# A change to a kernel

A Trainium2 kernel in Tile for eight cores. Each change is traced through the code before it is run; then its result is given, and at the end why.

## The inputs

From the reference program:

~~~python
kernel_name = 'mk_xattn_ffn_d1_seqx_r8_8b2222'
~~~

The reference program's inputs, by name, type and shape, before any split over the cores:

~~~text
x: bfloat16 [8, 128, 128]
ctx_1024: bfloat16 [8, 120, 128]
L0_xattn_Wq: bfloat16 [128, 128]
L0_xattn_bq: bfloat16 [128]
L0_xattn_Wk: bfloat16 [128, 128]
L0_xattn_bk: bfloat16 [128]
L0_xattn_Wv: bfloat16 [128, 128]
L0_xattn_bv: bfloat16 [128]
L0_ffn_gate_w: bfloat16 [8, 128]
L0_ffn_w1: bfloat16 [8, 512, 128]
L0_ffn_w2: bfloat16 [8, 128, 512]
L0_ffn_w3: bfloat16 [8, 512, 128]
~~~

## The kernel

This version passes the check below.

~~~python
import math
import concourse.bass as bass
import concourse.tile as tile
from concourse import mybir
from concourse.libnrt import PhysicalAddress, get_dma_mask_from_physical, logical_to_physical_core_id
BF16 = mybir.dt.bfloat16
F32 = mybir.dt.float32
ALU = mybir.AluOpType
ACT = mybir.ActivationFunctionType
ENG = mybir.EngineType
ALL = ("core_a", "core_b", "hbm")
LOW = ("core_b", "hbm")
GROUP = [list(range(8))]
POOL = [ENG.Pool]
S = 128
SK = 120
D = 128
E = 8
HC = 4
NP = 4
def die_targets(arm):
    base = arm.logical - arm.logical % 8
    die = arm.logical % 8 // 4 * 4
    cores = [logical_to_physical_core_id(base + die + r, arm.node_id_4) for r in range(4)]
    masks = {get_dma_mask_from_physical(int(arm) % 128, c) for c in cores}
    assert len(masks) == 1
    return masks.pop(), cores
def input_shard_spec():
    return {
        "x": (ALL, None, None),
        "ctx_1024": (ALL, None, None),
        "L0_ffn_w1": (None, LOW, None),
        "L0_ffn_w2": (None, None, LOW),
        "L0_ffn_w3": (None, LOW, None),
    }
def kernel(tc: tile.TileContext, ins: dict, outs: list) -> None:
    nc = tc.nc
    out = outs[0]
    x = ins["x"][0]
    ctx = ins["ctx_1024"][0]
    col = lambda ap: ap.rearrange("(p o) -> p o", o=1)
    row = lambda ap: ap.rearrange("(o f) -> o f", o=1)
    scale = 1.0 / math.sqrt(D)
    rows2 = lambda ap: ap.rearrange("j r f -> (j r) f").rearrange("(i q c) f -> q i (c f)", q=128, c=2)
    with tc.sbuf_pool(name="sb", bufs=1) as sb, tc.sbuf_pool(name="wk", bufs=3) as wk, \
            tc.psum_pool(name="ps", bufs=2) as pp, \
            tc.manual_schedule(engines={ENG.DVE, ENG.Activation, ENG.PE, ENG.Pool, ENG.SP}):
        def load(eng, shape, src, name):
            t = sb.tile(shape, BF16, name=name)
            eng.dma_start(out=t[:], in_=src)
            return t
        def ps(shape, dt, name, tag):
            return pp.tile(shape, dt, name=name, tag=tag)
        wq_ = load(nc.sync, [D, D], ins["L0_xattn_Wq"][:, :], "wqw")
        ctxn = load(nc.sync, [SK, D], ctx, "ctxn")
        xn = load(nc.sync, [S, D], x, "xn")
        wk_ = load(nc.sync, [D, D], ins["L0_xattn_Wk"][:, :], "wkw")
        wn = {}
        wsrc = [rows2(ins[f"L0_ffn_w{n}"]) for n in (1, 3, 2)]
        for h in range(2):
            for m in range(3):
                wn[m, h] = load(nc.sync, [128, 2, 2 * D], wsrc[m][:, 2 * h:2 * h + 2, :], f"wn{m}{h}")
        nc.scalar.preload_act_table_set("natural_log_exp_and_others")
        ident = sb.tile([128, 128], BF16, name="ident")
        nc.vector.memset(ident[:], 0.0)
        ones = sb.tile([128, 128], BF16, name="ones")
        nc.vector.memset(ones[:], 1.0)
        eps = sb.tile([128, 1], F32, name="eps")
        nc.vector.memset(eps[:], 1e-5)
        nc.gpsimd.affine_select(out=ident[:], in_=ident[:], compare_op=ALU.not_equal, fill=1.0,
                                base=0, pattern=[[-1, 128]], channel_multiplier=1)
        bk_ = load(nc.gpsimd, [D, 1], col(ins["L0_xattn_bk"][:]), "bk")
        bq_ = load(nc.gpsimd, [D, 1], col(ins["L0_xattn_bq"][:]), "bq")
        wv_ = load(nc.gpsimd, [D, D], ins["L0_xattn_Wv"][:, :], "wvw")
        bv_ = load(nc.gpsimd, [1, D], row(ins["L0_xattn_bv"][:]), "bv")
        gw = load(nc.gpsimd, [E, D], ins["L0_ffn_gate_w"][:, :], "gw")
        cen = sb.tile([128, 128], BF16, name="cen")
        nc.vector.tensor_scalar(cen[:], ident[:], -1.0 / D, None, ALU.add)
        identf = sb.tile([128, 128], F32, name="identf")
        nc.vector.tensor_copy(identf[:], ident[:])
        pwq = ps([D, D], F32, "pwq", "A")
        nc.tensor.matmul(pwq[:], lhsT=cen[:], rhs=wq_[:], start=True, stop=True)
        wqc = sb.tile([D, D], BF16, name="wqc")
        nc.scalar.copy(wqc[:], pwq[:])
        pct = ps([D, SK], BF16, "pct", "B")
        nc.tensor.transpose(pct[:], ctxn[:], ident[:SK, :SK])
        ctxT = sb.tile([D, SK], BF16, name="ctxT")
        nc.vector.tensor_copy(ctxT[:], pct[:])
        pxt = ps([D, S], BF16, "pxt", "A")
        nc.tensor.transpose(pxt[:], xn[:], ident[:])
        xT = sb.tile([D, S], BF16, name="xT")
        nc.vector.tensor_copy(xT[:], pxt[:])
        pk = ps([D, SK], F32, "pk", "B")
        nc.tensor.matmul(pk[:], lhsT=wk_[:], rhs=ctxT[:], start=True, stop=True)
        kT = sb.tile([D, SK], BF16, name="kT")
        nc.scalar.activation(kT[:], pk[:], ACT.Identity, bias=bk_[:])
        pq = ps([D, S], F32, "pq", "A")
        nc.tensor.matmul(pq[:], lhsT=wqc[:], rhs=xT[:], start=True, stop=True)
        st = sb.tile([S, 6], F32, name="st")
        nc.vector.bn_stats(st[:], xn[:])
        mv = sb.tile([S, 2], F32, name="mv")
        nc.vector.bn_aggr(mv[:], st[:])
        bqb = sb.tile([D, S], BF16, name="bqb")
        nc.vector.tensor_scalar(bqb[:], ones[:], bq_[:], None, ALU.mult)
        qT = sb.tile([D, S], BF16, name="qT")
        nc.vector.tensor_copy(qT[:], pq[:])
        lnv = sb.tile([S, 1], F32, name="lnv")
        nc.scalar.activation(lnv[:], mv[:, 1:2], ACT.Ln, bias=eps[:])
        std = sb.tile([S, 1], F32, name="std")
        nc.scalar.activation(std[:], lnv[:], ACT.Exp, scale=0.5)
        rstd = sb.tile([S, 1], F32, name="rstd")
        nc.scalar.activation(rstd[:], lnv[:], ACT.Exp, scale=-0.5)
        pb = ps([S, SK], F32, "pb", "B")
        nc.tensor.matmul(pb[:], lhsT=bqb[:], rhs=kT[:], start=True, stop=True)
        beta = sb.tile([S, SK], F32, name="beta")
        nc.scalar.activation(beta[:], pb[:], ACT.Copy, scale=std[:])
        nrs = sb.tile([S, 1], F32, name="nrs")
        nc.vector.tensor_scalar(nrs[:], rstd[:], -scale, None, ALU.mult)
        psc = ps([S, SK], F32, "psc", "A")
        nc.tensor.matmul(psc[:], lhsT=qT[:], rhs=kT[:], start=True, stop=True)
        s = sb.tile([S, SK], F32, name="s")
        nmax = sb.tile([S, 1], F32, name="nmax")
        nc.vector.tensor_tensor_reduce(out=s[:], in0=psc[:], in1=beta[:], scale=nrs[:], scalar=1e30,
                                       op0=ALU.add, op1=ALU.min, accum_out=nmax[:])
        pexp = sb.tile([S, SK], BF16, name="pexp")
        ssum = sb.tile([S, 1], F32, name="ssum")
        nc.scalar.activation(pexp[:], s[:], ACT.Exp, bias=nmax[:], scale=-1.0, accum_out=ssum[:])
        wtp, mine = [], []
        for i in range(NP):
            wtp.append(ps([128, 3, 2, 128], BF16, f"wt{i}", "CD"[i % 2]))
            mine.append(sb.tile([128, 768], BF16, name=f"mine{i}"))
        def wtrans(i, m):
            src = wn[m, i // 2][:, i % 2, :]
            for c in range(2):
                nc.tensor.transpose(wtp[i][:, m, c, :], src[:, c * D:(c + 1) * D], ident[:])
        def evac13(i):
            nc.scalar.copy(mine[i][:, :512].rearrange("p (m f c) -> p m c f", m=2, c=2), wtp[i][:, 0:2])
        def evac2(i):
            nc.vector.tensor_copy(mine[i][:, 512:], wtp[i][:, 2].rearrange("p c f -> p (c f)"))
        for m in range(2):
            wtrans(0, m)
            wtrans(1, m)
        pv = ps([SK, D], F32, "pv", "B")
        nc.tensor.matmul(pv[:], lhsT=ctxT[:], rhs=wv_[:], start=True, stop=False)
        nc.tensor.matmul(pv[:], lhsT=ones[0:1, :SK], rhs=bv_[:], start=False, stop=True)
        v = sb.tile([SK, D], BF16, name="v")
        nc.scalar.copy(v[:], pv[:])
        wtrans(0, 2)
        wtrans(1, 2)
        evac13(0)
        evac2(0)
        rs = sb.tile([S, 1], F32, name="rs")
        nc.vector.reciprocal(rs[:], ssum[:])
        ppt = ps([SK, S], BF16, "ppt", "A")
        nc.tensor.transpose(ppt[:], pexp[:], ident[:])
        pT = sb.tile([SK, S], BF16, name="pT")
        nc.vector.tensor_copy(pT[:], ppt[:])
        evac13(1)
        evac2(1)
        wtrans(2, 0)
        wtrans(3, 0)
        po = ps([S, D], F32, "po", "B")
        nc.tensor.matmul(po[:], lhsT=pT[:], rhs=v[:], start=True, stop=True)
        for m in range(1, 3):
            wtrans(2, m)
            wtrans(3, m)
        x1 = sb.tile([S, D], F32, name="x1")
        nc.vector.scalar_tensor_tensor(x1[:], po[:], rs[:], xn[:], ALU.mult, ALU.add)
        st2 = sb.tile([S, 6], F32, name="st2")
        nc.vector.bn_stats(st2[:], x1[:])
        mv2 = sb.tile([S, 2], F32, name="mv2")
        nc.vector.bn_aggr(mv2[:], st2[:])
        lnv2 = sb.tile([S, 1], F32, name="lnv2")
        nc.scalar.activation(lnv2[:], mv2[:, 1:2], ACT.Ln, bias=eps[:])
        rstd2 = sb.tile([S, 1], F32, name="rstd2")
        nc.scalar.activation(rstd2[:], lnv2[:], ACT.Exp, scale=-0.5)
        evac13(2)
        evac2(2)
        x2 = sb.tile([S, D], BF16, name="x2")
        nc.vector.tensor_scalar(x2[:], x1[:], mv2[:, 0:1], rstd2[:], ALU.subtract, ALU.mult)
        px2 = ps([D, S], BF16, "px2", "A")
        nc.tensor.transpose(px2[:], x2[:], ident[:])
        evac13(3)
        evac2(3)
        x2T = sb.tile([D, S], BF16, name="x2T")
        nc.vector.tensor_copy(x2T[:], px2[:])
        warm = sb.tile([S, 1], F32, name="warm")
        nc.scalar.activation(warm[:], rstd2[:], ACT.Silu)
        every = [sb.tile([128, HC, 768], BF16, name=f"every{j}") for j in range(NP)]
        with tc.collective(replica_groups=GROUP, shared_outs=[t[:] for t in every], sems=NP) as cc:
            for arm in tc.SwitchCoreId(POOL, n=128):
                slot = arm.logical % 4
                mask, cores = die_targets(arm)
                for j in range(NP):
                    cc.remote_dma_fused([bass.RemoteDMATransfer(
                        dma_engine_mask=mask, srcs=[bass.Src(mine[j][:])],
                        dsts=[bass.Dst(every[j][:, slot, :], rid=PhysicalAddress.from_phys(c).rid,
                                       pnc=PhysicalAddress.from_phys(c).pnc, write_sem=cc.sems[j].sem)
                              for c in cores])])
            for j in range(NP):
                cc.wait_inc(cc.sems[j], 64, acquire=[every[j][:]])
        x2f = sb.tile([S, D], F32, name="x2f")
        nc.vector.tensor_scalar(x2f[:], x1[:], mv2[:, 0:1], rstd2[:], ALU.subtract, ALU.mult)
        px2f = ps([D, S], F32, "px2f", "D")
        nc.tensor.transpose(px2f[:], x2f[:], identf[:])
        x2fT = sb.tile([D, S], F32, name="x2fT")
        nc.vector.tensor_copy(x2fT[:], px2f[:])
        pgw = ps([D, E], BF16, "pgw", "D")
        nc.tensor.transpose(pgw[:], gw[:], ident[:E, :E])
        gwT = sb.tile([D, E], F32, name="gwT")
        nc.scalar.copy(gwT[:], pgw[:])
        pg = ps([S, E], F32, "pg", "D")
        nc.tensor.matmul(pg[:], lhsT=x2fT[:], rhs=gwT[:], start=True, stop=True)
        g = sb.tile([S, E], F32, name="g")
        nc.vector.tensor_copy(g[:], pg[:])
        top = sb.tile([S, 8], F32, name="top")
        nc.vector.max(top[:], g[:])
        df = sb.tile([S, 1], F32, name="df")
        nc.vector.tensor_scalar(df[:], top[:, 0:1], top[:, 1:2], None, ALU.subtract)
        th = sb.tile([S, 1], F32, name="th")
        def up_w(e, hc, m):
            o = (m * 2 + e % 2) * 128
            return every[e // 2][:, hc, o:o + 128]
        def down_w(e, hc):
            w = every[e // 2][:, hc, 512:].rearrange("p (c i q) -> p i q c", c=2, i=2)
            return w[:, e % 2]
        def up(e):
            h1 = ps([128, HC, S], F32, "h1", "A")
            h3 = ps([128, HC, S], F32, "h3", "B")
            for hc in range(HC):
                nc.tensor.matmul(h1[:, hc, :], lhsT=up_w(e, hc, 0), rhs=x2T[:], start=True, stop=True)
            for hc in range(HC):
                nc.tensor.matmul(h3[:, hc, :], lhsT=up_w(e, hc, 1), rhs=x2T[:], start=True, stop=True)
            av = wk.tile([128, HC, S], BF16, name="av")
            nc.scalar.activation(av[:], h1[:], ACT.Silu)
            gt = wk.tile([128, HC, S], BF16, name="gt")
            nc.vector.tensor_mul(gt[:], av[:], h3[:])
            return gt
        def down(e, gt):
            y = ps([S, D], F32, "y", "CD"[e % 2])
            for hc in range(HC):
                nc.tensor.matmul(y[:], lhsT=gt[:, hc, :], rhs=down_w(e, hc),
                                 start=(hc == 0), stop=(hc == HC - 1))
            return y
        acc = [x1]
        def combine(e, y):
            last = e == E - 1
            nxt = sb.tile([S, D], BF16 if last else F32, name=f"acc{e}")
            if e < E - 2:
                yc = wk.tile([S, D], F32, name="yc")
                nc.scalar.activation(yc[:], y[:], ACT.Copy, scale=comb[:, e:e + 1])
                nc.gpsimd.tensor_add(nxt[:], yc[:], acc[0][:])
            else:
                nc.vector.scalar_tensor_tensor(nxt[:], y[:], comb[:, e:e + 1], acc[0][:], ALU.mult, ALU.add)
            acc[0] = nxt
        gt = up(0)
        nc.scalar.activation(th[:], df[:], ACT.Tanh, scale=0.5)
        wlo = sb.tile([S, 1], F32, name="wlo")
        nc.gpsimd.tensor_scalar(wlo[:], th[:], -0.5, 0.5, ALU.mult, ALU.add)
        ca = sb.tile([S, E], F32, name="ca")
        nc.gpsimd.tensor_scalar(ca[:], g[:], top[:, 0:1], th[:], ALU.is_ge, ALU.mult)
        cb = sb.tile([S, E], F32, name="cb")
        nc.gpsimd.tensor_scalar(cb[:], g[:], top[:, 1:2], wlo[:], ALU.is_ge, ALU.mult)
        comb = sb.tile([S, E], F32, name="comb")
        nc.gpsimd.tensor_add(comb[:], ca[:], cb[:])
        for e in range(E):
            nxt = up(e + 1) if e + 1 < E else None
            combine(e, down(e, gt))
            gt = nxt
        allo = sb.tile([64, 8, 2 * D], BF16, name="allo")
        with tc.collective(replica_groups=GROUP, shared_outs=[allo[:]], sems=1, stream="out") as cc:
            inc = cc.remote_dma_broadcast_einops(allo[:], acc[0][:], remote_sem=cc.sems[0],
                                                 repeat="R (p c) f -> S p R (c f)", sizes={"c": 2})
            cc.wait_inc(cc.sems[0], inc, acquire=[allo[:]])
        nc.sync.dma_start(out=out.rearrange("b (p c) d -> p b (c d)", c=2), in_=allo[:])
~~~

## The check

Each version is built for the chip and then run in the instruction-level simulator with its race detector on. The run must end, and the outputs must be finite and agree with the reference within bounds. A version can fail by a data race, a semaphore race, a deadlock, NaN or inf, wrong values, a read of memory that it has not written, or a refusal by the build. The simulator fills memory that was never written with NaN and refuses most reads of bytes that still belong to an earlier tile. Tile gives a tile its slot at its first write; tiles of one tag take their slots in the order in which the code first writes them, while other ready work may be reordered; a deadlock over slots is found when the kernel is built. The race detector takes semaphore waits and drains, with what follows from them, as order. Queue order serves between TensorE's matmuls and transposes, except in the row-tile case below; on another engine it does not order a compute instruction's write after an earlier compute instruction's read, whatever the distance. It also counts as data races, when nothing orders them, two engines on one PSUM bank and 32-partition quadrant, reads included; two matmuls from different row tiles of one tiling mode into one bank and quadrant; and two Pool instructions in which different Q7 cores both read or both write the same 16 partitions, the cores being counted from each operand's start partition. A wait on an engine's compute instruction covers its earlier compute instructions. Most reads of SBUF or PSUM bytes last written under another tensor's name are refused, padding included.

## Change 1, to the kernel above

~~~diff
--- before.py
+++ after.py
@@ -9,7 +9,6 @@
 ACT = mybir.ActivationFunctionType
 ENG = mybir.EngineType
 ALL = ("core_a", "core_b", "hbm")
-LOW = ("core_b", "hbm")
 GROUP = [list(range(8))]
 POOL = [ENG.Pool]
 S = 128
@@ -17,21 +16,17 @@
 D = 128
 E = 8
 HC = 4
-NP = 4
-def die_targets(arm):
-    base = arm.logical - arm.logical % 8
-    die = arm.logical % 8 // 4 * 4
-    cores = [logical_to_physical_core_id(base + die + r, arm.node_id_4) for r in range(4)]
-    masks = {get_dma_mask_from_physical(int(arm) % 128, c) for c in cores}
-    assert len(masks) == 1
-    return masks.pop(), cores
+HP = 2
+def sibling(arm):
+    core = logical_to_physical_core_id(arm.logical ^ 1, arm.node_id_4)
+    return get_dma_mask_from_physical(int(arm) % 128, core), PhysicalAddress.from_phys(core)
 def input_shard_spec():
     return {
         "x": (ALL, None, None),
         "ctx_1024": (ALL, None, None),
-        "L0_ffn_w1": (None, LOW, None),
-        "L0_ffn_w2": (None, None, LOW),
-        "L0_ffn_w3": (None, LOW, None),
+        "L0_ffn_w1": (None, "hbm", None),
+        "L0_ffn_w2": (None, None, "hbm"),
+        "L0_ffn_w3": (None, "hbm", None),
     }
 def kernel(tc: tile.TileContext, ins: dict, outs: list) -> None:
     nc = tc.nc
@@ -41,7 +36,9 @@
     col = lambda ap: ap.rearrange("(p o) -> p o", o=1)
     row = lambda ap: ap.rearrange("(o f) -> o f", o=1)
     scale = 1.0 / math.sqrt(D)
-    rows2 = lambda ap: ap.rearrange("j r f -> (j r) f").rearrange("(i q c) f -> q i (c f)", q=128, c=2)
+    wsrc = [ins["L0_ffn_w1"].rearrange("e (q c) f -> q e (c f)", c=2),
+            ins["L0_ffn_w3"].rearrange("e (q c) f -> q e (c f)", c=2),
+            ins["L0_ffn_w2"].rearrange("e d h -> d e h")]
     with tc.sbuf_pool(name="sb", bufs=1) as sb, tc.sbuf_pool(name="wk", bufs=3) as wk, \
             tc.psum_pool(name="ps", bufs=2) as pp, \
             tc.manual_schedule(engines={ENG.DVE, ENG.Activation, ENG.PE, ENG.Pool, ENG.SP}):
@@ -56,8 +53,7 @@
         xn = load(nc.sync, [S, D], x, "xn")
         wk_ = load(nc.sync, [D, D], ins["L0_xattn_Wk"][:, :], "wkw")
         wn = {}
-        wsrc = [rows2(ins[f"L0_ffn_w{n}"]) for n in (1, 3, 2)]
-        for h in range(2):
+        for h in range(4):
             for m in range(3):
                 wn[m, h] = load(nc.sync, [128, 2, 2 * D], wsrc[m][:, 2 * h:2 * h + 2, :], f"wn{m}{h}")
         nc.scalar.preload_act_table_set("natural_log_exp_and_others")
@@ -86,20 +82,20 @@
         nc.tensor.transpose(pct[:], ctxn[:], ident[:SK, :SK])
         ctxT = sb.tile([D, SK], BF16, name="ctxT")
         nc.vector.tensor_copy(ctxT[:], pct[:])
+        st = sb.tile([S, 6], F32, name="st")
+        nc.vector.bn_stats(st[:], xn[:])
         pxt = ps([D, S], BF16, "pxt", "A")
         nc.tensor.transpose(pxt[:], xn[:], ident[:])
         xT = sb.tile([D, S], BF16, name="xT")
         nc.vector.tensor_copy(xT[:], pxt[:])
+        mv = sb.tile([S, 2], F32, name="mv")
+        nc.vector.bn_aggr(mv[:], st[:])
         pk = ps([D, SK], F32, "pk", "B")
         nc.tensor.matmul(pk[:], lhsT=wk_[:], rhs=ctxT[:], start=True, stop=True)
         kT = sb.tile([D, SK], BF16, name="kT")
         nc.scalar.activation(kT[:], pk[:], ACT.Identity, bias=bk_[:])
         pq = ps([D, S], F32, "pq", "A")
         nc.tensor.matmul(pq[:], lhsT=wqc[:], rhs=xT[:], start=True, stop=True)
-        st = sb.tile([S, 6], F32, name="st")
-        nc.vector.bn_stats(st[:], xn[:])
-        mv = sb.tile([S, 2], F32, name="mv")
-        nc.vector.bn_aggr(mv[:], st[:])
         bqb = sb.tile([D, S], BF16, name="bqb")
         nc.vector.tensor_scalar(bqb[:], ones[:], bq_[:], None, ALU.mult)
         qT = sb.tile([D, S], BF16, name="qT")
@@ -125,45 +121,43 @@
         pexp = sb.tile([S, SK], BF16, name="pexp")
         ssum = sb.tile([S, 1], F32, name="ssum")
         nc.scalar.activation(pexp[:], s[:], ACT.Exp, bias=nmax[:], scale=-1.0, accum_out=ssum[:])
-        wtp, mine = [], []
-        for i in range(NP):
-            wtp.append(ps([128, 3, 2, 128], BF16, f"wt{i}", "CD"[i % 2]))
-            mine.append(sb.tile([128, 768], BF16, name=f"mine{i}"))
-        def wtrans(i, m):
-            src = wn[m, i // 2][:, i % 2, :]
-            for c in range(2):
-                nc.tensor.transpose(wtp[i][:, m, c, :], src[:, c * D:(c + 1) * D], ident[:])
-        def evac13(i):
-            nc.scalar.copy(mine[i][:, :512].rearrange("p (m f c) -> p m c f", m=2, c=2), wtp[i][:, 0:2])
-        def evac2(i):
-            nc.vector.tensor_copy(mine[i][:, 512:], wtp[i][:, 2].rearrange("p c f -> p (c f)"))
-        for m in range(2):
-            wtrans(0, m)
-            wtrans(1, m)
+        mine, every, wtp = [], [], []
+        for e in range(E):
+            mine.append(sb.tile([128, 6, 128], BF16, name=f"mine{e}"))
+            every.append(sb.tile([128, 6, 128], BF16, name=f"every{e}"))
+        def wtrans(e, ms=(0, 1, 2)):
+            if len(wtp) == e:
+                wtp.append(ps([128, 6, 128], BF16, f"wt{e}", "C"))
+            for m in ms:
+                src = wn[m, e // 2][:, e % 2, :]
+                src = src.rearrange("d (q c) -> c d q", c=2) if m == 2 else src.rearrange("q (c f) -> c q f", c=2)
+                for c in range(2):
+                    nc.tensor.transpose(wtp[e][:, 2 * m + c, :], src[c], ident[:])
+        def evac(e, eng):
+            (nc.scalar.copy if eng == "act" else nc.vector.tensor_copy)(mine[e][:], wtp[e][:])
+        wtrans(0)
         pv = ps([SK, D], F32, "pv", "B")
         nc.tensor.matmul(pv[:], lhsT=ctxT[:], rhs=wv_[:], start=True, stop=False)
         nc.tensor.matmul(pv[:], lhsT=ones[0:1, :SK], rhs=bv_[:], start=False, stop=True)
         v = sb.tile([SK, D], BF16, name="v")
         nc.scalar.copy(v[:], pv[:])
-        wtrans(0, 2)
-        wtrans(1, 2)
-        evac13(0)
-        evac2(0)
+        wtrans(1)
+        evac(0, "dve")
+        evac(1, "act")
         rs = sb.tile([S, 1], F32, name="rs")
         nc.vector.reciprocal(rs[:], ssum[:])
         ppt = ps([SK, S], BF16, "ppt", "A")
         nc.tensor.transpose(ppt[:], pexp[:], ident[:])
         pT = sb.tile([SK, S], BF16, name="pT")
         nc.vector.tensor_copy(pT[:], ppt[:])
-        evac13(1)
-        evac2(1)
-        wtrans(2, 0)
-        wtrans(3, 0)
+        wtrans(2, (0, 1))
         po = ps([S, D], F32, "po", "B")
         nc.tensor.matmul(po[:], lhsT=pT[:], rhs=v[:], start=True, stop=True)
-        for m in range(1, 3):
-            wtrans(2, m)
-            wtrans(3, m)
+        wtrans(2, (2,))
+        evac(2, "act")
+        pgw = ps([D, E], BF16, "pgw", "D")
+        nc.tensor.transpose(pgw[:], gw[:], ident[:E, :E])
+        wtrans(3)
         x1 = sb.tile([S, D], F32, name="x1")
         nc.vector.scalar_tensor_tensor(x1[:], po[:], rs[:], xn[:], ALU.mult, ALU.add)
         st2 = sb.tile([S, 6], F32, name="st2")
@@ -174,72 +168,47 @@
         nc.scalar.activation(lnv2[:], mv2[:, 1:2], ACT.Ln, bias=eps[:])
         rstd2 = sb.tile([S, 1], F32, name="rstd2")
         nc.scalar.activation(rstd2[:], lnv2[:], ACT.Exp, scale=-0.5)
-        evac13(2)
-        evac2(2)
+        gwT = sb.tile([D, E], F32, name="gwT")
+        nc.scalar.copy(gwT[:], pgw[:])
+        x1c = sb.tile([S, D], F32, name="x1c")
+        nc.vector.tensor_scalar(x1c[:], x1[:], mv2[:, 0:1], None, ALU.subtract)
+        wtrans(4)
+        px1c = ps([D, S], F32, "px1c", "D")
+        nc.tensor.transpose(px1c[:], x1c[:], identf[:])
         x2 = sb.tile([S, D], BF16, name="x2")
-        nc.vector.tensor_scalar(x2[:], x1[:], mv2[:, 0:1], rstd2[:], ALU.subtract, ALU.mult)
+        nc.vector.tensor_scalar(x2[:], x1c[:], rstd2[:], None, ALU.mult)
         px2 = ps([D, S], BF16, "px2", "A")
         nc.tensor.transpose(px2[:], x2[:], ident[:])
-        evac13(3)
-        evac2(3)
+        evac(3, "dve")
         x2T = sb.tile([D, S], BF16, name="x2T")
         nc.vector.tensor_copy(x2T[:], px2[:])
         warm = sb.tile([S, 1], F32, name="warm")
         nc.scalar.activation(warm[:], rstd2[:], ACT.Silu)
-        every = [sb.tile([128, HC, 768], BF16, name=f"every{j}") for j in range(NP)]
-        with tc.collective(replica_groups=GROUP, shared_outs=[t[:] for t in every], sems=NP) as cc:
-            for arm in tc.SwitchCoreId(POOL, n=128):
-                slot = arm.logical % 4
-                mask, cores = die_targets(arm)
-                for j in range(NP):
-                    cc.remote_dma_fused([bass.RemoteDMATransfer(
-                        dma_engine_mask=mask, srcs=[bass.Src(mine[j][:])],
-                        dsts=[bass.Dst(every[j][:, slot, :], rid=PhysicalAddress.from_phys(c).rid,
-                                       pnc=PhysicalAddress.from_phys(c).pnc, write_sem=cc.sems[j].sem)
-                              for c in cores])])
-            for j in range(NP):
-                cc.wait_inc(cc.sems[j], 64, acquire=[every[j][:]])
-        x2f = sb.tile([S, D], F32, name="x2f")
-        nc.vector.tensor_scalar(x2f[:], x1[:], mv2[:, 0:1], rstd2[:], ALU.subtract, ALU.mult)
-        px2f = ps([D, S], F32, "px2f", "D")
-        nc.tensor.transpose(px2f[:], x2f[:], identf[:])
-        x2fT = sb.tile([D, S], F32, name="x2fT")
-        nc.vector.tensor_copy(x2fT[:], px2f[:])
-        pgw = ps([D, E], BF16, "pgw", "D")
-        nc.tensor.transpose(pgw[:], gw[:], ident[:E, :E])
-        gwT = sb.tile([D, E], F32, name="gwT")
-        nc.scalar.copy(gwT[:], pgw[:])
-        pg = ps([S, E], F32, "pg", "D")
-        nc.tensor.matmul(pg[:], lhsT=x2fT[:], rhs=gwT[:], start=True, stop=True)
-        g = sb.tile([S, E], F32, name="g")
-        nc.vector.tensor_copy(g[:], pg[:])
-        top = sb.tile([S, 8], F32, name="top")
-        nc.vector.max(top[:], g[:])
-        df = sb.tile([S, 1], F32, name="df")
-        nc.vector.tensor_scalar(df[:], top[:, 0:1], top[:, 1:2], None, ALU.subtract)
-        th = sb.tile([S, 1], F32, name="th")
-        def up_w(e, hc, m):
-            o = (m * 2 + e % 2) * 128
-            return every[e // 2][:, hc, o:o + 128]
-        def down_w(e, hc):
-            w = every[e // 2][:, hc, 512:].rearrange("p (c i q) -> p i q c", c=2, i=2)
-            return w[:, e % 2]
+        wtrans(5)
+        x1cT = sb.tile([D, S], F32, name="x1cT")
+        nc.vector.tensor_copy(x1cT[:], px1c[:])
+        evac(4, "dve")
+        evac(5, "dve")
+        hrs = sb.tile([S, 1], F32, name="hrs")
+        nc.gpsimd.tensor_scalar(hrs[:], rstd2[:], 0.5, None, ALU.mult)
+        def wsl(e, hc, m):
+            return (mine[e] if hc < HP else every[e])[:, 2 * m + hc % HP, :]
         def up(e):
             h1 = ps([128, HC, S], F32, "h1", "A")
             h3 = ps([128, HC, S], F32, "h3", "B")
             for hc in range(HC):
-                nc.tensor.matmul(h1[:, hc, :], lhsT=up_w(e, hc, 0), rhs=x2T[:], start=True, stop=True)
+                nc.tensor.matmul(h1[:, hc, :], lhsT=wsl(e, hc, 0), rhs=x2T[:], start=True, stop=True)
             for hc in range(HC):
-                nc.tensor.matmul(h3[:, hc, :], lhsT=up_w(e, hc, 1), rhs=x2T[:], start=True, stop=True)
+                nc.tensor.matmul(h3[:, hc, :], lhsT=wsl(e, hc, 1), rhs=x2T[:], start=True, stop=True)
             av = wk.tile([128, HC, S], BF16, name="av")
             nc.scalar.activation(av[:], h1[:], ACT.Silu)
             gt = wk.tile([128, HC, S], BF16, name="gt")
             nc.vector.tensor_mul(gt[:], av[:], h3[:])
             return gt
         def down(e, gt):
-            y = ps([S, D], F32, "y", "CD"[e % 2])
+            y = ps([S, D], F32, "y", "C")
             for hc in range(HC):
-                nc.tensor.matmul(y[:], lhsT=gt[:, hc, :], rhs=down_w(e, hc),
+                nc.tensor.matmul(y[:], lhsT=gt[:, hc, :], rhs=wsl(e, hc, 2),
                                  start=(hc == 0), stop=(hc == HC - 1))
             return y
         acc = [x1]
@@ -254,7 +223,30 @@
                 nc.vector.scalar_tensor_tensor(nxt[:], y[:], comb[:, e:e + 1], acc[0][:], ALU.mult, ALU.add)
             acc[0] = nxt
         gt = up(0)
-        nc.scalar.activation(th[:], df[:], ACT.Tanh, scale=0.5)
+        wtrans(6)
+        pg = ps([S, E], F32, "pg", "D")
+        nc.tensor.matmul(pg[:], lhsT=x1cT[:], rhs=gwT[:], start=True, stop=True)
+        g = sb.tile([S, E], F32, name="g")
+        nc.vector.tensor_copy(g[:], pg[:])
+        top = sb.tile([S, 8], F32, name="top")
+        nc.vector.max(top[:], g[:])
+        df = sb.tile([S, 1], F32, name="df")
+        nc.vector.tensor_scalar(df[:], top[:, 0:1], top[:, 1:2], None, ALU.subtract)
+        th = sb.tile([S, 1], F32, name="th")
+        nc.scalar.activation(th[:], df[:], ACT.Tanh, scale=hrs[:])
+        evac(6, "act")
+        nxt = up(1)
+        wtrans(7)
+        evac(7, "dve")
+        with tc.collective(replica_groups=GROUP, shared_outs=[t[:] for t in every], sems=E) as cc:
+            for arm in tc.SwitchCoreId(POOL, n=128):
+                mask, to = sibling(arm)
+                for e in range(E):
+                    cc.remote_dma_fused([bass.RemoteDMATransfer(
+                        dma_engine_mask=mask, srcs=[bass.Src(mine[e][:])],
+                        dsts=[bass.Dst(every[e][:], rid=to.rid, pnc=to.pnc, write_sem=cc.sems[e].sem)])])
+            for e in range(E):
+                cc.wait_inc(cc.sems[e], 16, acquire=[every[e][:]])
         wlo = sb.tile([S, 1], F32, name="wlo")
         nc.gpsimd.tensor_scalar(wlo[:], th[:], -0.5, 0.5, ALU.mult, ALU.add)
         ca = sb.tile([S, E], F32, name="ca")
@@ -264,9 +256,8 @@
         comb = sb.tile([S, E], F32, name="comb")
         nc.gpsimd.tensor_add(comb[:], ca[:], cb[:])
         for e in range(E):
-            nxt = up(e + 1) if e + 1 < E else None
             combine(e, down(e, gt))
-            gt = nxt
+            gt, nxt = nxt, (up(e + 2) if e + 2 < E else None)
         allo = sb.tile([64, 8, 2 * D], BF16, name="allo")
         with tc.collective(replica_groups=GROUP, shared_outs=[allo[:]], sems=1, stream="out") as cc:
             inc = cc.remote_dma_broadcast_einops(allo[:], acc[0][:], remote_sem=cc.sems[0],
~~~

### Trace

1. The hunks in order.
 - Constants: `LOW`, `NP` and `die_targets` go. `HP = 2` and `sibling(arm)` come in. The FFN weights are sharded over `"hbm"` only.
 - `wsrc`: new views of w1, w3 and w2; loads run `h` in 0..3.
 - `st`/`mv` move earlier in the code.
 - `mine[e]` and `every[e]` become eight pairs of [128, 6, 128] BF16. `wt{e}` takes tag C, and `evac` goes to ACT or DVE.
 - `pgw` (tag D) and `gwT` move earlier. `x1c`, `px1c`, `x1cT` and `hrs` replace the `x2f` chain. The old collective is removed here.
 - `up`/`down` read weights through `wsl`. `y` moves to tag C alone.
 - After `gt = up(0)`: `wtrans(6)`, router, `evac(6)`, `up(1)`, `wtrans(7)`, `evac(7)`, and only then the new collective with 8 semaphores.
 - Final loop: `up(e + 2)` is issued after `combine(e, ...)`.

2. Shapes. Four shards of 128 hidden rows over LOW match HC = 4 and `slot = arm.logical % 4`, so hidden is 512. With one axis of two values a core holds 256 rows. `"e (q c) f -> q e (c f)"` with c=2 gives [128, 8, 256], and slice `2*h:2*h+2` for h=0..3 covers e=0..7. w2 as `"d e h"` is [128, 8, 256]. Each load destination is [128, 2, 256], so they agree.

3. Are the weight planes consistent? For m=0, `src[c]` is [q, f]; its transpose is [f, q], the lhsT for hidden rows 2q+c. For m=2, `"d (q c) -> c d q"` picks hidden 2q+c, and the transpose is [q, d]. Plane index `2*m + c` runs 0..5. `wsl(e, hc, m)` uses `2*m + hc % 2`, so h1, h3 and w2 agree on the hidden row. Own half first and sibling half second is only a different order of the sum on each core. This closes.

4. PSUM slots. Tags A, B, C, D with bufs=2 make 8 banks. `wt{e}` is 6*128*2 = 1536 bytes, one bank. Tag C order: wt0..wt5, wt6, wt7, y0, y1 and on.
 - wt2 needs wt0 released: `evac(0, "dve")` stands before it.
 - wt3 needs wt1: `evac(1, "act")` stands before it.
 - wt4 needs wt2: `evac(2, "act")` is on ACT before `lnv2`, and its inputs come from PE work already issued.
 - wt5 needs wt3: `evac(3, "dve")` follows `x2`, which needs `rstd2` and `x1c`, none of which needs wt5.
 - wt6 needs wt4, wt7 needs wt5: both evacuations are issued before `up(0)`.
 - y0 needs wt6 and y1 needs wt7: both are evacuated before the loop.
No cycle appears here. Tag D (pgw, px1c, pg): pg reuses the pgw slot, which `gwT` reads much earlier.

5. Router values. `x1cT` holds x1 minus its mean, so `pg` lacks the factor rstd2. That factor is positive per row, so top-2 choice and `is_ge` against the same `g` are unchanged. The gap is put right by `scale=hrs[:]` with `hrs` = 0.5 * rstd2, a [128,1] operand on ACT, which the Trainium skill's ScalarE page allows. `hrs` on Pool reads SBUF only. Closed.

6. Who writes `every[e]` before its first read? The only writer in the code is the collective: `bass.Dst(every[e][:], ... write_sem=cc.sems[e].sem)`, acquired by `cc.wait_inc(cc.sems[e], 16, acquire=[every[e][:]])`. No memset and no load touches it. The reader is `(mine[e] if hc < HP else every[e])[:, 2 * m + hc % HP, :]`.

7. Running `up(0)`: hc=0,1 read `mine[0]` planes 0,1, written by `evac(0, "dve")`. hc=2 reads `every[0][:, 0, :]` and hc=3 `every[0][:, 1, :]` for h1; planes 2 and 3 follow for h3. `gt = up(0)` stands before `wtrans(6)`, and `nxt = up(1)` likewise before the `with tc.collective(...)` block. In the earlier version the collective stood above `up`, so its acquire preceded the reads; that block was removed from there and the new one comes after two `up` calls.

8. Can some other order still save these reads? Dependences are taken from the order in which accesses are traced. At `up(0)` no write of `every[0]` has been traced, so no read-after-write edge exists; the later collective gets a write-after-read edge instead, and so must come after the matmuls. PE is in the `manual_schedule` set, and its instructions also stand in this order. The collective moreover sends `mine[6]` and `mine[7]`; `wtrans(7)` on PE is issued after `up(1)`. The sibling runs the same program, so its send comes late too. Nothing delays PE for data from the sibling. The first such read, h1 at hc=2 for e=0, therefore meets bytes that nothing has written.

9. Which form does the failure take? The slot of `every[0]` is given at its first write, which is after the read in code order. Either the read finds a tile with no written bytes in the simulator, or the build objects to it. The printed rules name the read of unwritten memory directly; NaN passing through `h1` would be the consequence if the read were let through. The printed lines do not show whether the builder refuses a read of a tile without a slot.

10. Remaining places. `up(2)` is traced after the collective and reads acquired data: e=2 comes in the loop at e=0, and e=7 at e=5. These are sound. Semaphores: one send of 16 per `cc.sems[e]` from one sibling, waited at 16; the old count was 4 senders * 16 = 64, so the counts agree. `gt, nxt` rotation: e=0 uses up(0), e=1 uses up(1), e=6 and e=7 use the last two; `wk` bufs=3 covers the live `gt`.

11. Weighing: layout, slots, router scale and semaphore counts close. One fault stands on every schedule: `up(0)` and `up(1)` read `every[0]` and `every[1]` ahead of the only code that fills them. The expected failure is a read of never-written memory at the hc=2 matmul of `up(0)`; a build refusal, or NaN, is the less likely form.

Verdict before the run: it reads memory that it has not written, or goes out of bounds (chance of passing: 4 in 100).

### Result

The version read memory that it had not written, or went out of bounds.

~~~text
concourse.bass_interp.WorkerFailure: Worker process crashed during simulation: 1 (exit code 1), 2 (exit code 1), 3 (exit code 1), 4 (exit code 1), 5 (exit code 1), 6 (exit code 1), 7 (exit code 1), 8 (exit code 1)
Worker 1 raised RuntimeError: Attempt to read data for sbuf tensor every0_208 (id: 50) accessed memory that's uninitialized
(The other workers' errors are in this exception's `raised`, and on stderr.)
~~~

## Trying a fix

Steps 6 to 8 found this fault. The message's `every0_208` is `every[0]`, first read by `up(0)` at hc=2. The acquiring collective must precede `up(0)` and `up(1)`, and since it also sends `mine[6]` and `mine[7]`, their transposes and evacuations must precede it too.

~~~diff
--- before.py
+++ after.py
@@ -223,18 +223,6 @@
                 nc.vector.scalar_tensor_tensor(nxt[:], y[:], comb[:, e:e + 1], acc[0][:], ALU.mult, ALU.add)
             acc[0] = nxt
-        gt = up(0)
         wtrans(6)
-        pg = ps([S, E], F32, "pg", "D")
-        nc.tensor.matmul(pg[:], lhsT=x1cT[:], rhs=gwT[:], start=True, stop=True)
-        g = sb.tile([S, E], F32, name="g")
-        nc.vector.tensor_copy(g[:], pg[:])
-        top = sb.tile([S, 8], F32, name="top")
-        nc.vector.max(top[:], g[:])
-        df = sb.tile([S, 1], F32, name="df")
-        nc.vector.tensor_scalar(df[:], top[:, 0:1], top[:, 1:2], None, ALU.subtract)
-        th = sb.tile([S, 1], F32, name="th")
-        nc.scalar.activation(th[:], df[:], ACT.Tanh, scale=hrs[:])
         evac(6, "act")
-        nxt = up(1)
         wtrans(7)
         evac(7, "dve")
@@ -248,4 +236,16 @@
             for e in range(E):
                 cc.wait_inc(cc.sems[e], 16, acquire=[every[e][:]])
+        gt = up(0)
+        pg = ps([S, E], F32, "pg", "D")
+        nc.tensor.matmul(pg[:], lhsT=x1cT[:], rhs=gwT[:], start=True, stop=True)
+        g = sb.tile([S, E], F32, name="g")
+        nc.vector.tensor_copy(g[:], pg[:])
+        top = sb.tile([S, 8], F32, name="top")
+        nc.vector.max(top[:], g[:])
+        df = sb.tile([S, 1], F32, name="df")
+        nc.vector.tensor_scalar(df[:], top[:, 0:1], top[:, 1:2], None, ALU.subtract)
+        th = sb.tile([S, 1], F32, name="th")
+        nc.scalar.activation(th[:], df[:], ACT.Tanh, scale=hrs[:])
+        nxt = up(1)
         wlo = sb.tile([S, 1], F32, name="wlo")
         nc.gpsimd.tensor_scalar(wlo[:], th[:], -0.5, 0.5, ALU.mult, ALU.add)
~~~

Every `mine[e]` is now written before the sends, and every `every[e]` is acquired before `up` reads it. `wt6` and `wt7` reuse slots freed by `evac(4)` and `evac(5)`; their own evacuations precede `y`, and no send of `mine[e]` depends on received data, so no cycle appears. Tile totals and the count of 16 are unchanged. The remaining risk is a fault hidden by the first: the `"hbm"` pairing with `sibling`, or the one-destination transfer. Both look consistent. Chance of passing: 85 in 100.

The patched version passed the check.

The run confirms that reads placed after the acquiring collective pass; the patched version was not run on a chip. The patch cures the fault. A second collective, with its acquire before `up(6)`, could send `mine[6]` and `mine[7]`. With the single collective of the patch, `wtrans(6)` and `wtrans(7)` stand before `up(0)` on PE, more order than its reads need, and the change's interleaving there is given up.

## Why change 1 failed

`cc.wait_inc` executes nothing by default: of the accesses to the buffers in `acquire=`, it holds only those that come later in the code. In the kernel before the change the collective preceded `up(0)`, with every buffer in `acquire=`.

By the code, a chip would be harmed too: the matmuls into h1 and h3 would take stale SBUF bytes as half of the w1 and w3 weights of experts 0 and 1. The w2 planes are read only by `down`, after the acquire.

The trace in hindsight. The forecast of the trace was right. Steps 6 and 7 decided it, and both hold.

Step 4's slot order also holds: the patched version keeps the same order of tiles in every tag, and it was built and passed.

Step 8's "must come after the matmuls" rests on a guess about the edge that Tile draws; the result does not need it. Step 9 left open a build refusal or NaN; the message settles it as a read in simulation.

To carry over. When a collective is moved later in a Tile kernel, list every read of the data that it delivers and check that each still stands after the `wait_inc` whose `acquire=` names the buffer read, since that declaration holds only later accesses.
